# A change to a kernel

A Trainium2 kernel in raw Bass. Each change is traced through the code before it is run; then its result is given, and at the end why.

## The inputs

From the reference program:

~~~python
kernel_name = 'mk_perceiver_d1_seqx_r2_9a9650'
~~~

The reference program's inputs, by name, type and shape:

~~~text
x: float32 [16, 64, 512]
ctx_768: float32 [16, 1601, 384]
L0_xattn_ln1_g: float32 [512]
L0_xattn_ln1_b: float32 [512]
L0_xattn_ln2_g: float32 [384]
L0_xattn_ln2_b: float32 [384]
L0_xattn_Wq: float32 [512, 512]
L0_xattn_bq: float32 [512]
L0_xattn_Wk: float32 [384, 512]
L0_xattn_bk: float32 [512]
L0_xattn_Wv: float32 [384, 512]
L0_xattn_bv: float32 [512]
L0_xattn_Wo: float32 [512, 512]
L0_xattn_bo: float32 [512]
L0_attn_Wq: float32 [512, 512]
L0_attn_bq: float32 [512]
L0_attn_Wk: float32 [512, 512]
L0_attn_bk: float32 [512]
L0_attn_Wv: float32 [512, 512]
L0_attn_bv: float32 [512]
L0_attn_Wo: float32 [512, 512]
L0_attn_bo: float32 [512]
L0_attn_rel_emb: float32 [1023, 32]
L0_ffn_W1: float32 [2048, 512]
L0_ffn_b1: float32 [2048]
L0_ffn_W2: float32 [512, 2048]
L0_ffn_b2: float32 [512]
~~~

## The kernel

This version passes the check below. Parts that the changes do not touch are left out, as marked.

~~~python
from contextlib import ExitStack
import concourse.bass as bass
from concourse import mybir
F32 = mybir.dt.float32
F16 = mybir.dt.float16
BF16 = mybir.dt.bfloat16
ALU = mybir.AluOpType
ACT = mybir.ActivationFunctionType
AX = mybir.AxisListType
P = 128
def build_program(nc, A, out, dump=None):
    B, L, D = A["x"].shape
    _, S, DC = A["ctx_768"].shape
    E = A["L0_xattn_Wq"].shape[1]
    ROWS = B * L
    NT = ROWS // P
    KD, KC, KE = D // P, DC // P, E // P
    FT = S // P
    TAIL = S - FT * P
    NJ = FT + 1
    GROUPS = [range(0, 4), range(4, 9), range(9, NJ)]
    NG = len(GROUPS)
    GROUP_OF = {j: g for g, js in enumerate(GROUPS) for j in js}
    BANKT = 512 // L
    SCALE = float(E) ** -0.5
    EPS = 1e-5
    ctx = ExitStack()
    with ctx:
        def sb(name, shape, dt=F32, stack=ctx):
            return stack.enter_context(nc.sbuf_tensor(name, shape, dt))
        def sem(name):
            return ctx.enter_context(nc.semaphore(name))
        bank = [ctx.enter_context(nc.psum_tensor(f"bank{i}", [P, 512], F32)) for i in range(2)]
        scores_ps = [ctx.enter_context(nc.psum_tensor(f"scores_ps{i}", [P, 1024], F32)) for i in range(2)]
        u_ps = ctx.enter_context(nc.psum_tensor("u_ps", [P, 512], F32))
        max_ps = ctx.enter_context(nc.psum_tensor("max_ps", [P, 512], F32))
        ones_f = sb("ones_f", [P, P])
        ident_f = sb("ident_f", [P, P])
        ident_h = sb("ident_h", [P, P], F16)
        ones_h = sb("ones_h", [P, P], F16)
        minus_half = sb("minus_half", [P, 16])
        x_sb = sb("x_sb", [P, NT, D])
        VEC = {}
        rows = 0
        for key, n in (("xattn_ln1_g", KD), ("xattn_ln1_b", KD), ("xattn_bq", KE), ("xattn_bk", KE),
                       ("xattn_ln2_g", KC), ("xattn_ln2_b", KC), ("xattn_bv", KE), ("attn_bq", KD),
                       ("attn_bk", KD), ("ffn_b1", A["L0_ffn_b1"].shape[0] // P)):
            VEC[key] = (rows, n)
            rows += n
        NVEC = rows
        vec = sb("vec", [P, NVEC])
        vec_s = sb("vec_s", [P, NVEC])
        def cols(key, c):
            return vec_s[:, VEC[key][0] + c:VEC[key][0] + c + 1]
        def col(key, c):
            return vec[:, VEC[key][0] + c:VEC[key][0] + c + 1]
        yT_all = sb("yT_all", [P, KD, ROWS])
        cT = yT_all[:, 0:KC, :]
        sel_b = sb("sel_b", [P, P], BF16)
        t_vec = sb("t_vec", [P, KE])
        u_const = sb("u_const", [P, KC])
        c_const = sb("c_const", [P, 1])
        sv_vec = sb("sv_vec", [P, KE])
        AREA = 173 * 1024 + 288
        area = sb("area", [P, AREA // 4])
        def carve(at, shape, dt=F32):
            size = 1
            for n in shape[1:]:
                size *= n
            size *= mybir.dt.size(dt)
            assert at % 4 == 0 and at + size <= AREA, (at, size)
            v = area[0:shape[0], at // 4:(at + size + 3) // 4]
            v = v if dt == F32 else v.bitcast(dt)
            if len(shape) > 2:
                letters = "abcde"[:len(shape) - 1]
                v = v.rearrange(f"p ({' '.join(letters)}) -> p {' '.join(letters)}", **{l: n for l, n in zip(letters[1:], shape[2:])})
            return v, at + (size + 3) // 4 * 4
        at = 0
        wq, at = carve(at, [P, KD, E])
        wk, at = carve(at, [P, KC, E])
        wqT, at = carve(at, [P, KE, D])
        wkT, at = carve(at, [P, KE, DC + 1])
        wqk, at = carve(at, [P, KD, DC + 1])
# ... lines 84 to 88 left out
        xwvo, at = carve(at, [P, KC, D])
# ... lines 90 to 94 left out
        xvo_bias, at = carve(at, [P, D])
# ... lines 96 to 98 left out
        H = D // A["L0_attn_rel_emb"].shape[1]
        DH = D // H
        HC = P // DH
        HP = H // 2
        REL = 2 * L
        MAXP = (A["L0_attn_rel_emb"].shape[0] + 1) // 2
        rows16, _ = carve(at, [P, 5, H])
        rel_rows, at = carve(at, [REL, HC, DH])
        relbd, at = carve(at, [P, HC, REL])
        xbo, at = carve(at, [P, D])
        abo, at = carve(at, [P, D])
        fb2, at = carve(at, [P, D])
        small, at = carve(at, [P, 64])
# ... lines 112 to 120 left out
        a_all, at = carve(at, [P, B, NPART * KC + 1, L], BF16)
# ... lines 122 to 137 left out
        mxa, at = carve(at, [P, L])
        mxb, at = carve(at, [P, L])
        mx, at = carve(at, [P, P])
        mq, at = carve(at, [L, 1])
        mbc, at = carve(at, [P, L])
        rz, at = carve(at, [P, L])
        at = 0
        awq, at = carve(at, [P, KD, D])
        awk, at = carve(at, [P, KD, D])
        awv, at = carve(at, [P, KD, D])
        awo, at = carve(at, [P, KD, D])
        assert at <= DENSE_KEPT
        at = DENSE_BIG
        w1T, at = carve(at, [P, KD, F], F16)
        w2T, at = carve(at, [P, KF, D], F16)
        c2T, at = carve(at, [P, KC, P])
        yn, at = carve(at, [P, D])
        yT, at = carve(at, [P, KD, P])
        q2T, at = carve(at, [P, KD, P])
        kbd, at = carve(at, [P, KD, 2, HC, L])
        vbd, at = carve(at, [P, HP, 2, 2, DH])
        anti_f, _ = carve(at, [P, P])
        gs, at = carve(at, [P, H, REL])
        rsk, at = carve(at, [P, H, L])
        early_wraw = [carve(at + i * WPIECE * 4, [P, WPIECE])[0] for i in range(2)]
        ssb, at = carve(at, [P, H, L])
        psb, at = carve(at, [P, H, L])
        ptT, at = carve(at, [P, HP, P])
        ctxT, at = carve(at, [P, KD, P])
        zn, at = carve(at, [P, D])
        zh, at = carve(at, [P, KD, P], F16)
        zl, at = carve(at, [P, KD, P], F16)
        wneg, _ = carve(at, [P, WPIECE], F16)
        wter = [carve(at + (i + 1) * WPIECE * 2, [P, WPIECE], F16)[0] for i in range(3)]
        gf, at = carve(at, [P, KF, P])
        gh, at = carve(at, [P, KF, P], F16)
        gl, at = carve(at, [P, KF, P], F16)
        xb2, at = carve(at, [P, D])
        ot, at = carve(at, [P, D])
        xc, at = carve(at, [P, D])
        zc, at = carve(at, [P, D])
        wraw = [None, None]
        for i in range(2):
            wraw[i], at = carve(at, [P, WPIECE])
        wraw += early_wraw
        def sm(a, n=1):
            return small[:, a:a + n]
        STAT1, MV1, VE1, RS1, STAT2, MV2, VE2, RS2 = 0, 6, 8, 9, 10, 16, 18, 19
        WSUM, WSCALE, WTHR, WNTHR, BMAX, FS, FINV, BEXP = 20, 28, 30, 32, 39, 40, 41, 42
        ksc = sm(48, KD)
        skew = nc.dram_tensor("skew", (P, H * REL), F32, kind="Internal").ap()
        ws, wr, ww = bank[0], bank[1], max_ps
        gbank = [scores_ps[1][:, 0:512], scores_ps[1][:, 512:1024]]
        names = """consts_ready ident_ready vec_loaded vec_T vec_ready wq_loaded wk_loaded
            ln_stat ln_aggr ln_var ln_rstd ln_done xT_ready yT_out prep_ps prep_out uc_ready a_fp32 a_part
            xvo_loaded wo_ps wo_out sel_ready raw_tail_zero bn_done aggr_done var_ready negmu_ready rstd_ready nb_ready xn_done hi_ready lo_ready
            tp_ready evac_done score_done max_a max_b max_tail max_all maxT_ready maxq_ready maxbc_ready maxbc_copied
            sub_done exp_done ph_ready pl_ready pv_done rz_ready c_ready out_stored
            dense_loaded rows_loaded abv_loaded zeros_done rel_ps rel_step ab_step wsum_done wthr_ready neg_done ter_done turned_w_ps turned_w
            small_done
            c2_ready o_ps o_taken yT_ps yT_taken q2_ps q2_taken k2_ps k2_taken v2_ps v2_taken
            g_ps g_taken g_stored r_loaded s_ps s_step clip_done radd_done rowmax_done rowsub_done rowexp_done rowsum_done
            inv_step pn_done pt_ps pt_taken ctx_ps ctx_taken ao_ps ao_taken zT_ps zh_taken zT_taken f_ps gelu_done
            gh_ready gl_ready0 gl_ready1 out_ps out_ready x1_step st1 ag1 va1 rs1 y_ready st2 ag2 va2 rs2 z_ready xb_ready
            xb2_ready stored ab2_step""".split()
        s = {n: sem(n) for n in names}
        raw_loaded = [[sem(f"raw_loaded{u}{g}") for g in range(NG)] for u in range(2)]
        x_loaded = [sem(f"x_loaded{h}") for h in range(2)]
        wsum_loaded = [sem(f"wsum_loaded{i}") for i in range(4)]
        wraw_loaded = [sem(f"wraw_loaded{i}") for i in range(4)]
        acur_loaded = [sem(f"acur_loaded{u}") for u in range(2)]
        ctx_in = A["ctx_768"]
        NAF = NPART * (KC + 1)
        tb = [scores_ps[0][:, 0:512], scores_ps[0][:, 512:1024], scores_ps[1][:, 0:512], scores_ps[1][:, 512:1024]]
        xb3 = [bank[0], bank[1], max_ps]
        OUT_WKT = KE
        OUT_WQT = OUT_WKT + KE
        OUT_S = OUT_WQT + KE
        OUT_T = OUT_S + KE
        OUT_QK = OUT_T + KD
        OUT_UC = OUT_QK + 1
        OUT_C = OUT_UC + 1
        XVO_TURNED, XVO_ROW = KE, KE + KC + 1
        WO_OUT = KE
        XVO_EARLY = KE + 2
        EXTRA = {0: ("fold", 0, tb[2], ("a_fp32", KC + 1)),
                 2: ("fold", 1, tb[3], ("a_fp32", KC + 1)),
                 4: ("xvo", XVO_EARLY, u_ps, ("wo_out", WO_OUT + XVO_EARLY - 2)),
                 6: ("fold", 2, tb[2], ("a_fp32", NAF + 1)),
                 8: ("xvo", XVO_EARLY + 1, tb[3], ("a_fp32", NAF + 2)),
                 10: ("fold", 3, u_ps, ("wo_out", WO_OUT + XVO_EARLY)),
                 12: ("xvo", XVO_EARLY + 2, tb[2], ("a_fp32", NAF + 3))}
        FBANK = [wr, ww, wr, ww]
        TURN_AT = [{"k": [0], "relative": [1, 2], "values": [3]},
                   {"scores": [4], "xattn_o": [5], "y_turn": [6], "q": [7], "k": [8], "relative": [9], "att_turn": [10, 11],
                    "values": [12], "att_values": [13], "att_o": [14, 15]}]
        W_BUF = [0, 1, 2, 3, 0, 1, 0, 1]
        W_BEFORE = {4: 0, 5: 1, 6: 4, 7: 5}
        NW = 8
        def w_piece(i):
            if i < NW // 2:
                return A["L0_ffn_W1"].rearrange("(c p) e -> p c e", p=P)[:, 4 * i:4 * i + 4, :]
            return A["L0_ffn_W2"].rearrange("(c p) e -> p c e", p=P)[:, i - 4:i - 3, :]
        def before(k, u):
            return (k, 0) if u == 1 else (k - 1, 1)
        def after(k, u):
            return (k, 1) if u == 0 else (k + 1, 0)
        def turned(u, j):
            return bank[(u + j) % 2][:, 0:KC * P].bitcast(F16).rearrange("p (h c k) -> p h c k", h=2, c=KC)
        PV_AT = {j: (2, [j + 5]) for j in range(8)}
        PV_AT |= {9: (1, [0, 1]), 10: (1, [2]), 11: (1, [3]), 12: (1, [4])}
        def back(k, u, d):
            return (k, u) if d == 0 else back(*before(k, u), d - 1)
        def at_least(eng, semaphore, value):
            if not (isinstance(value, int) and value <= 0):
                eng.wait_ge(semaphore, value)
        def wait_alone(eng, semaphore, value):
# ... lines 255 to 257 left out
        def rows(t):
            return slice(t * P, (t + 1) * P) if isinstance(t, int) else bass.ds(t * P, P)
# ... lines 260 to 272 left out
        def _(sp):
            sp.dma_start(wk[:, :, :], A["L0_xattn_Wk"].rearrange("(c p) e -> p c e", p=P)).then_inc(s["wk_loaded"], 16)
            sp.dma_start(wq[:, :, :], A["L0_xattn_Wq"].rearrange("(c p) e -> p c e", p=P)).then_inc(s["wq_loaded"], 16)
            for key, (r, n) in VEC.items():
                sp.dma_start(vec_rows[r:r + n, :], A["L0_" + key].rearrange("(c p) -> c p", p=P)).then_inc(s["vec_loaded"], 16)
            for t in range(NT):
                sp.dma_start(x_sb[:, t, :], A["x"].rearrange("b l d -> (b l) d")[t * P:(t + 1) * P, :]).then_inc(x_loaded[t // (NT // 2)], 16)
            def load_group(n, u, g):
# ... lines 281 to 283 left out
                sp.dma_start(raw[u][:, js[0]:js[-1] + 1, :], full[:, js[0]:js[-1] + 1, :]).then_inc(raw_loaded[u][g], 16)
                if g == NG - 1:
                    tail = ctx_in[n, FT * P:S, :] if isinstance(n, int) else ctx_in[bass.ds(n, 1), FT * P:S, :].squeeze(0)
                    sp.dma_start(raw[u][0:TAIL, FT, :], tail).then_inc(raw_loaded[u][g], 16)
            for g in range(NG):
                load_group(0, 0, g)
            sp.wait_ge(s["prep_ps"], 2 * KE + KD + 4)
            sp.dma_start(xwv, A["L0_xattn_Wv"].rearrange("(c p) e -> p c e", p=P)).then_inc(s["xvo_loaded"], 16)
            sp.dma_start(xwo, A["L0_xattn_Wo"].rearrange("(c p) e -> p c e", p=P)).then_inc(s["xvo_loaded"], 16)
            sp.wait_ge(s["xT_ready"], NT)
            for g in range(NG):
                load_group(1, 1, g)
            def load_a(n, u):
                sp.dma_start(acur[u][:, :, :], a_all[:, n, :, :] if isinstance(n, int) else
                             a_all[:, bass.ds(n, 1), :, :].squeeze(1)).then_inc(acur_loaded[u], 16)
            sp.wait_ge(s["a_part"], NAF)
            load_a(0, 0)
            load_a(1, 1)
            def load_next(k, u, between=None):
                for g in range(NG):
                    wait_alone(sp, s["lo_ready"], NJ * 2 * k + NJ * u + GROUPS[g][-1] + 1)
# ... lines 305 to 307 left out
                wait_alone(sp, s["score_done"], NJ * 2 * k + NJ * (u + 1))
                load_a(2 * k + 2 + u, u)
            def load_for_sum(i):
                if i >= 4:
                    sp.wait_ge(s["wsum_done"], i - 3)
                src = w_piece(i)
                sp.dma_start(wsum_raw[:, i % 4, :].rearrange("p (c e) -> p c e", c=src.shape[1]), src).then_inc(wsum_loaded[i % 4], 16)
            load_next(0, 0)
            load_next(0, 1)
            sp.wait_ge(s["a_part"], 2 * NAF)
            sp.wait_ge(s["wo_ps"], XVO_ROW + 1)
            for i in range(4):
                load_for_sum(i)
            first_rel = MAXP - 1 - L
            for h in range(HC):
                sp.dma_start(rel_rows[:, h, :], A["L0_attn_rel_emb"][first_rel:first_rel + REL, :]).then_inc(s["rows_loaded"], 16)
            for dst, key in ((xbo, "xattn_bo"), (abo, "attn_bo"), (fb2, "ffn_b2")):
                sp.dma_start(dst, A["L0_" + key].partition_broadcast(P)).then_inc(s["rows_loaded"], 16)
            def more_for_sum(g):
                load_for_sum(4 + g)
                if g == NG - 1:
                    load_for_sum(NW - 1)
            load_next(1, 0, more_for_sum)
            load_next(1, 1)
            sp.wait_ge(s["wsum_done"], NW)
            for dst, key in ((awq, "attn_Wq"), (awk, "attn_Wk"), (awv, "attn_Wv"), (awo, "attn_Wo")):
                sp.dma_start(dst, A["L0_" + key].rearrange("(c p) e -> p c e", p=P)).then_inc(s["dense_loaded"], 16)
            with sp.Fori(2, B // 2 - 1) as k:
                load_next(k, 0)
                load_next(k, 1)
            sp.wait_ge(s["c_ready"], B)
            def load_w(i):
                if i in W_BEFORE:
                    sp.wait_ge(s["ter_done"], W_BEFORE[i] + 1)
                src = w_piece(i)
                sp.dma_start(wraw[W_BUF[i]].rearrange("p (c e) -> p c e", c=src.shape[1]), src).then_inc(wraw_loaded[W_BUF[i]], 16)
            for i in range(4):
                load_w(i)
            sp.wait_ge(s["xb_ready"], 1)
            sp.dma_start(abv, A["L0_attn_bv"].partition_broadcast(P)).then_inc(s["abv_loaded"], 16)
            for i in range(4, 6):
                load_w(i)
            def skew_store(t):
                at_least(sp, s["radd_done"], t)
                sp.wait_ge(s["g_taken"], KD * (t + 1))
                sp.dma_start(skew, gs.rearrange("p h r -> p (h r)")).then_inc(s["g_stored"], 16)
            def skew_load(t):
                sp.wait_ge(s["g_stored"], 16 * (t + 1))
                for v in range(2):
                    src = bass.AP(tensor=skew.tensor, offset=v * L * H * REL + L - 1, ap=[[H * REL - 1, L], [REL, H], [1, L]])
                    sp.dma_start(rsk[v * L:(v + 1) * L, :, :], src).then_inc(s["r_loaded"], 16)
            def store(t):
                wait_alone(sp, s["out_ready"], t + 1)
                sp.dma_start(out_rows[rows(t), :], ot).then_inc(s["stored"], 16)
            def dense(t, c1, c2, c3):
                if c1:
                    skew_store(t)
                    skew_load(t)
                if isinstance(t, int) and t == 0:
                    for i in range(6, NW):
                        load_w(i)
                if c3:
                    store(t - 2)
            run_dense(sp, dense)
            sp.wait_ge(s["stored"], 16 * NT)
        @block.gpsimd
        def _(pool):
            pool.memset(ones_f[:, :], 1.0).then_inc(s["consts_ready"], 1)
            pool.memset(minus_half[:, :], -0.5).then_inc(s["consts_ready"], 1)
            pool.wait_ge(s["consts_ready"], 2)
            pool.affine_select(out=ident_f[:, :], in_=ones_f[:, :], compare_op=ALU.is_equal, fill=0.0, base=0,
                               pattern=[[-1, P]], channel_multiplier=1).then_inc(s["ident_ready"], 1)
            pool.memset(sel_b[:, :], 0.0).then_inc(s["sel_ready"], 1)
            pool.wait_ge(s["sel_ready"], 1)
            for row in (0, 64, 96):
                pool.memset(sel_b[row:row + 1, :], 1.0).then_inc(s["sel_ready"], 1)
            pool.wait_ge(s["sel_ready"], 4)
            for i in range(4):
                sl = slice(NT // 2 * (i % 2), NT // 2 * (i % 2 + 1))
                pool.wait_ge(s["ln_var"], i + 1)
                pool.tensor_tensor(ln_r[:, sl], ln_ve[:, sl], minus_half[:, 0:NT // 2], ALU.pow).then_inc(s["ln_rstd"], 1)
            def rstd(k, u, g):
                n = 2 * k + u
                js = GROUPS[g]
                sl = slice(js[0], js[-1] + 1)
                pool.wait_ge(s["var_ready"], NG * n + g + 1)
                pool.tensor_tensor(rs[u][:, sl], ve[u][:, sl], minus_half[:, 0:len(js)], ALU.pow).then_inc(s["rstd_ready"], 1)
# ... lines 395 to 432 left out
            pool.wait_ge(s["rows_loaded"], 16 * (HC + 3))
# ... lines 434 to 441 left out
            def dense(t, c1, c2, c3):
# ... lines 443 to 446 left out
                if c2:
                    pw(VE2, RS2, t - 1, "va2", "rs2")
                    pool.wait_ge(s["ao_taken"], t)
                    at_least(pool, s["out_ready"], t - 1)
# ... lines 451 to 453 left out
        def _(act):
            act.wait_ge(s["ident_ready"], 1)
            act.copy(ident_h[:, :], ident_f[:, :]).then_inc(s["ident_ready"], 1)
            act.copy(ones_h[:, :], ones_f[:, :]).then_inc(s["ident_ready"], 1)
            act.wait_ge(s["vec_ready"], 2)
            for e in range(KE):
                act.wait_ge(s["prep_ps"], e + 1)
                act.copy(wkT[:, e, 0:DC], tb[e][:, 0:DC]).then_inc(s["prep_out"], 1)
            for e in range(KE):
                act.wait_ge(s["prep_ps"], KE + e + 1)
                act.copy(wqT[:, e, :], tb[e]).then_inc(s["prep_out"], 1)
# ... lines 465 to 470 left out
            for c in range(KD):
                act.wait_ge(s["prep_ps"], 2 * KE + 3 + c)
                act.activation(wqk[:, c, :], tb[c][:, 0:DC + 1], ACT.Identity, bias=0.0, scale=col("xattn_ln1_g", c)).then_inc(s["prep_out"], 1)
            act.wait_ge(s["prep_ps"], 2 * KE + KD + 4)
            act.copy(u_const[:, :], u_ps[:, 8:8 + KC]).then_inc(s["prep_out"], 1)
            act.copy(c_const[:, :], u_ps[:, 16:17]).then_inc(s["prep_out"], 1)
            def rows_out(h):
                for t in range(NT // 2 * h, NT // 2 * (h + 1)):
                    act.wait_ge(s["xT_ready"], t + 1)
                    act.copy(yT_all[:, :, t * P:(t + 1) * P], xb3[t % 3][:, :].rearrange("p (c r) -> p c r", c=KD)).then_inc(s["yT_out"], 1)
            def parts_out(h, part, cs=range(KC + 1)):
                HB = 512 // L
                for c in cs:
                    act.wait_ge(s["a_fp32"], NAF * h + (KC + 1) * part + c + 1)
                    if c < KC:
                        dst = a_all[:, h * HB:(h + 1) * HB, KC * part + c, :]
                        act.copy(dst, a_f[:, c, :].rearrange("p (b l) -> p b l", l=L)).then_inc(s["a_part"], 1)
                    else:
                        r = slice((0, 64, 96)[part], P)
                        act.copy(a_all[r, h * HB:(h + 1) * HB, NPART * KC, :],
                                 a_f[r, c, :].rearrange("p (b l) -> p b l", l=L)).then_inc(s["a_part"], 1)
            def xvo_out(i, src):
# ... lines 493 to 496 left out
                elif i <= XVO_TURNED:
                    act.copy(wvT[:, i - 1, :], src[:, 0:DC]).then_inc(s["wo_out"], 1)
# ... lines 499 to 501 left out
                else:
                    act.copy(xvo_bias, src[:, :]).then_inc(s["wo_out"], 1)
# ... lines 504 to 517 left out
            def high_part(k, u, j):
# ... lines 519 to 521 left out
                at_least(act, s["pv_done"], NJ * (n - 2) + j + 1 if not isinstance(n, int) or n >= 2 else 0)
                act.copy(xh[u][0:m, j, :], raw[u][0:m, j, :]).then_inc(s["hi_ready"], 1)
# ... lines 524 to 527 left out
            def p_high(k, u):
                n = 2 * k + u
                act.wait_ge(s["exp_done"], n + 1)
                act.copy(ph[u][:, :, :], pf[u][:, :, :]).then_inc(s["ph_ready"], 1)
# ... lines 532 to 560 left out
            step(1, 1, extra=3)
            with act.Fori(2, B // 2 - 1) as k:
                step(k, 0)
                step(k, 1)
            step(B // 2 - 1, 0)
            step(B // 2 - 1, 1)
            exps(B // 2 - 1, 1)
            p_high(B // 2 - 1, 1)
            def gelus(t, f4s):
                for f4 in f4s:
                    act.wait_ge(s["f_ps"], 4 * t + f4 + 1)
                    if f4 % 2 == 0:
                        at_least(act, s["gl_ready%d" % (f4 // 2)], t)
                    for f in range(4):
                        act.activation(gf[:, 4 * f4 + f, :], FBANK[f4][:, f * P:(f + 1) * P], ACT.Gelu, bias=col("ffn_b1", 4 * f4 + f),
                                       scale=1.0).then_inc(s["gelu_done"], 1)
            def row_exp(t):
                act.wait_ge(s["rowsub_done"], t + 1)
                act.activation(psb, ssb, ACT.Exp, bias=0.0, scale=1.0).then_inc(s["rowexp_done"], 1)
            def pt_out(t):
                for i in range(2):
                    act.wait_ge(s["pt_ps"], 2 * t + i + 1)
                    at_least(act, s["ctx_ps"], 2 * t)
                    act.copy(ptT[:, 4 * i:4 * i + 4, :].rearrange("p a b -> p (a b)"), gbank[i]).then_inc(s["pt_taken"], 1)
            def yT_out(t):
                act.wait_ge(s["yT_ps"], t + 1)
                at_least(act, s["v2_ps"], t)
                act.copy(yT.rearrange("p a b -> p (a b)"), ws[:, :]).then_inc(s["yT_taken"], 1)
            def q_out(t):
                act.wait_ge(s["q2_ps"], t + 1)
                for m in range(KD):
                    act.activation(q2T[:, m, :], wr[:, m * P:(m + 1) * P], ACT.Identity, bias=col("attn_bq", m), scale=1.0).then_inc(s["q2_taken"], 1)
            def k_out(t):
                if isinstance(t, int) and t == 0:
                    act.wait_ge(s["zeros_done"], 2)
                    act.wait_ge(s["small_done"], 1)
                act.wait_ge(s["k2_ps"], t + 1)
                for m in range(KD):
                    for h in range(HC):
                        act.activation(kbd[h * DH:(h + 1) * DH, m, :, h, :],
                                       ww[h * DH:(h + 1) * DH, m * P:(m + 1) * P].rearrange("p (b j) -> p b j", b=2), ACT.Identity,
                                       bias=ksc[h * DH:(h + 1) * DH, m:m + 1], scale=DH ** -0.5).then_inc(s["k2_taken"], 1)
            def g_out(t, cs):
                for c in cs:
                    act.wait_ge(s["g_ps"], KD * t + c + 1)
                    if c == cs[0]:
                        at_least(act, s["g_stored"], 16 * t)
                    act.copy(gs[:, HC * c:HC * (c + 1), :].rearrange("p a b -> p (a b)"), gbank[c % 2]).then_inc(s["g_taken"], 1)
            def z_out(t):
                act.wait_ge(s["zT_ps"], t + 1)
                at_least(act, s["f_ps"], 4 * t)
                act.copy(zh.rearrange("p a b -> p (a b)"), ww[:, :]).then_inc(s["zh_taken"], 1)
            def turned_out(t, place):
                if not isinstance(t, int) or t > 1:
                    return
                for g in TURN_AT[t].get(place, []):
                    act.wait_ge(s["turned_w_ps"], g + 1)
                    i, half = g // 2, g % 2
                    src = u_ps[:, :].bitcast(F16)
                    if i < NW // 2:
                        act.copy(w1T[:, 2 * half:2 * half + 2, 4 * i * P:4 * (i + 1) * P], src.rearrange("p (o f) -> p o f", o=2)).then_inc(s["turned_w"], 1)
                    else:
                        act.copy(w2T[:, 8 * half:8 * half + 8, (i - 4) * P:(i - 3) * P], src.rearrange("p (f o) -> p f o", f=8)).then_inc(s["turned_w"], 1)
            def dense(t, c1, c2, c3):
                turned_out(t, "scores")
                turned_out(t, "xattn_o")
                if c3:
                    z_out(t - 2)
                    gelus(t - 2, range(3))
                if c1:
                    yT_out(t)
                turned_out(t, "y_turn")
                if c3:
                    gelus(t - 2, [3])
                if c2:
                    row_exp(t - 1)
                if c1:
                    q_out(t)
                    turned_out(t, "q")
                    k_out(t)
                    turned_out(t, "k")
                    g_out(t, range(KD))
                turned_out(t, "relative")
                if c2:
                    pt_out(t - 1)
                for place in ("att_turn", "values", "att_values", "att_o"):
                    turned_out(t, place)
            run_dense(act, dense)
        @block.tensor
        def _(pe):
            pe.wait_ge(s["ident_ready"], 3)
            pe.wait_ge(s["vec_loaded"], 16 * len(VEC))
            pe.transpose(max_ps[:, 0:NVEC], vec_rows[:, :], ident_f[0:NVEC, 0:NVEC]).then_inc(s["vec_T"], 1)
            pe.wait_ge(s["wk_loaded"], 16)
            for e in range(KE):
                for c in range(KC):
                    ins = pe.transpose(tb[e][:, c * P:(c + 1) * P], wk[:, c, e * P:(e + 1) * P], ident_f[:, :])
                ins.then_inc(s["prep_ps"], 1)
            pe.wait_ge(s["wq_loaded"], 16)
            for e in range(KE):
                pe.wait_ge(s["prep_out"], e + 1)
                for c in range(KD):
                    ins = pe.transpose(tb[e][:, c * P:(c + 1) * P], wq[:, c, e * P:(e + 1) * P], ident_f[:, :])
                ins.then_inc(s["prep_ps"], 1)
            pe.wait_ge(s["vec_ready"], 2)
            for n, (w, vec_key, kk) in enumerate(((wk, "xattn_ln2_b", KC), (wq, "xattn_ln1_b", KD))):
                for e in range(KE):
                    for c in range(kk):
                        ins = pe.matmul(u_ps[:, KE * n + e:KE * n + e + 1], w[:, c, e * P:(e + 1) * P], col(vec_key, c),
                                        start=(c == 0), stop=(c == kk - 1))
                ins.then_inc(s["prep_ps"], 1)
            pe.wait_ge(s["prep_out"], OUT_S)
            for c in range(KD):
                for e in range(KE):
                    ins = pe.matmul(tb[c][:, 0:DC + 1], wqT[:, e, c * P:(c + 1) * P], wkT[:, e, :], start=(e == 0), stop=(e == KE - 1))
                ins.then_inc(s["prep_ps"], 1)
            pe.wait_ge(s["prep_out"], OUT_T)
            for m in range(KC):
                for e in range(KE):
                    ins = pe.matmul(u_ps[:, 8 + m:9 + m], wkT[:, e, m * P:(m + 1) * P], t_vec[:, e:e + 1], start=(e == 0), stop=(e == KE - 1))
            ins.then_inc(s["prep_ps"], 1)
            for e in range(KE):
                ins = pe.matmul(u_ps[:, 16:17], t_vec[:, e:e + 1].to_broadcast([P, P]), wkT[:, e, DC:DC + 1], start=(e == 0), stop=(e == KE - 1))
            ins.then_inc(s["prep_ps"], 1)
            def turn_rows(h):
                for t in range(NT // 2 * h, NT // 2 * (h + 1)):
                    pe.wait_ge(s["ln_done"], NT + t + 1)
                    at_least(pe, s["yT_out"], t - 2)
# ... lines 689 to 725 left out
            for m in range(KC + 1):
                fold(0, m, tb[m])
            turn_rows(1)
            pe.wait_ge(s["yT_out"], NT)
            for i in range(XVO_EARLY):
                at_least(pe, s["wo_out"], WO_OUT + i - 2 if i >= 2 else 0)
                xvo(i, (u_ps, max_ps)[i % 2])
            def turn(k, u, j):
                n, m = 2 * k + u, P if j < FT else TAIL
                pe.wait_ge(s["lo_ready"], NJ * n + j + 1)
                at_least(pe, s["evac_done"], NJ * n + j - 1)
# ... lines 737 to 741 left out
            def scores(k, u, j):
                n, m = 2 * k + u, P if j < FT else TAIL
                if j == 0:
# ... lines 745 to 750 left out
                    at_least(pe, s["sub_done"], n - 1)
                    pe.wait_ge(acur_loaded[u], 16 * (k + 1))
                if j % BANKT == 0:
                    w = min(BANKT, NJ - j)
                    o = scores_ps[u][:, j * L:(j + w) * L].rearrange("p (t q) -> p t q", t=w)
# ... lines 756 to 758 left out
                for c in range(KC):
                    for h, parts in ((0, range(3)), (1, range(2))):
                        for part in parts:
                            ins = pe.matmul(scores_ps[u][0:m, j * L:(j + 1) * L], xT[(u + j) % 2][:, h, c, 0:m],
# ... lines 763 to 772 left out
            def products(k, u, js):
                n = 2 * k + u
                if js[0] == 0:
                    pe.wait_ge(s["pl_ready"], n + 1)
                    at_least(pe, s["c_ready"], n)
# ... lines 778 to 818 left out
            def small_sums():
                pe.wait_ge(s["rel_step"], 1)
                pe.wait_ge(s["rows_loaded"], 16 * (HC + 3))
                pe.matmul(wr[:, 0:REL], rel_rows.rearrange("r h d -> r (h d)"), anti_f[:, :], start=True, stop=True).then_inc(s["rel_ps"], 1)
# ... lines 823 to 825 left out
                pe.transpose(gbank[0][0:1, 0:P], sm(BMAX), ident_f[:, :]).then_inc(s["rel_ps"], 1)
                pe.wait_ge(s["ab_step"], 2)
                pe.matmul(gbank[1][:, 0:2], ones_f[0:1, :], small[0:1, 44:46], start=True, stop=True).then_inc(s["rel_ps"], 1)
            def turn_w(t, place):
                if not isinstance(t, int) or t > 1:
                    return
                for g in TURN_AT[t].get(place, []):
                    i, half = g // 2, g % 2
                    pe.wait_ge(s["ter_done"], i + 1)
                    at_least(pe, s["turned_w"], g)
# ... lines 836 to 839 left out
            def xattn_o(t):
                pe.wait_ge(s["c2_ready"], t + 1)
                at_least(pe, s["ao_taken"], t - 1)
# ... lines 843 to 845 left out
            def att_scores(t):
                pe.wait_ge(s["k2_taken"], KD * HC * (t + 1))
                pe.wait_ge(s["q2_taken"], KD * (t + 1))
                at_least(pe, s["ctx_taken"], 4 * t)
                for c in range(KD):
                    for v in range(2):
                        ins = pe.matmul(scores_ps[0][v * L:(v + 1) * L, c * HC * L:(c + 1) * HC * L], q2T[:, c, v * L:(v + 1) * L],
# ... lines 853 to 866 left out
            def att_turn(t):
                pe.wait_ge(s["pn_done"], t + 1)
                for i in range(2):
                    for q in range(4):
                        hp = 4 * i + q
                        ins = pe.transpose(gbank[i][:, q * P:(q + 1) * P], psb[:, 2 * hp:2 * hp + 2, :].rearrange("p a b -> p (a b)"), ident_f[:, :])
                    ins.then_inc(s["pt_ps"], 1)
            def y_turn(t):
                pe.wait_ge(s["y_ready"], t + 1)
                for c in range(KD):
                    ins = pe.transpose(ws[:, c * P:(c + 1) * P], yn[:, c * P:(c + 1) * P], ident_f[:, :])
                ins.then_inc(s["yT_ps"], 1)
            def ffn_out(t, half):
                pe.wait_ge(s["gl_ready%d" % half], t + 1)
                if half == 0:
                    at_least(pe, s["out_ready"], t)
                for f in range(KF // 2 * half, KF // 2 * (half + 1)):
                    for g in (gh, gl):
                        ins = pe.matmul(u_ps[:, :], g[:, f, :], w2T[:, f, :], start=(f == 0 and g is gh), stop=(f == KF - 1 and g is gl))
                if half == 1:
                    ins.then_inc(s["out_ps"], 1)
            def att_values(t):
                pe.wait_ge(s["pt_taken"], 2 * (t + 1))
                pe.wait_ge(s["v2_taken"], 4 * (t + 1))
                for i in range(2):
                    for q in range(4):
                        hp = 4 * i + q
                        ins = pe.matmul(scores_ps[0][:, hp * P:(hp + 1) * P], vbd[:, hp, :, :, :].rearrange("p a b c -> p (a b c)"), ptT[:, hp, :],
                                        start=True, stop=True)
                    ins.then_inc(s["ctx_ps"], 1)
            def q_or_k(t, dst, w, done, c3):
                pe.wait_ge(s["yT_taken"], t + 1)
                if c3:
                    pe.wait_ge(s["gelu_done"], KF * (t - 2) + (12 if w is awq else 16))
                for m in range(KD):
                    for c in range(KD):
                        ins = pe.matmul(dst[:, m * P:(m + 1) * P], w[:, c, m * P:(m + 1) * P], yT[:, c, :], start=(c == 0), stop=(c == KD - 1))
                ins.then_inc(s[done], 1)
            def att_o(t):
                pe.wait_ge(s["ctx_taken"], 4 * (t + 1))
                for c in range(KD):
                    ins = pe.matmul(ws[:, :], ctxT[:, c, :], awo[:, c, :], start=(c == 0), stop=(c == KD - 1))
                ins.then_inc(s["ao_ps"], 1)
            def relative(t):
                pe.wait_ge(s["q2_taken"], KD * (t + 1))
                at_least(pe, s["pt_taken"], 2 * (t - 1))
# ... lines 913 to 919 stand in the diff
                    ins = pe.matmul(wr[:, :], yT[:, c, :], awv[:, c, :], start=(c == 0), stop=(c == KD - 1))
                ins.then_inc(s["v2_ps"], 1)
            def z_turn(t):
                pe.wait_ge(s["z_ready"], t + 1)
                for c in range(KD):
                    ins = pe.transpose(ww[:, c * P:(c + 1) * P], zn[:, c * P:(c + 1) * P], ident_f[:, :])
                ins.then_inc(s["zT_ps"], 1)
            def dense(t, c1, c2, c3):
                if c2:
                    att_scores(t - 1)
                turn_w(t, "scores")
                if c3:
                    z_turn(t - 2)
                if c1:
                    xattn_o(t)
                if isinstance(t, int) and t == 0:
                    small_sums()
                turn_w(t, "xattn_o")
                if c3:
                    if isinstance(t, int) and t == 2:
                        pe.wait_ge(s["turned_w"], 2 * NW)
                    ffn_in(t - 2, range(3))
                if c1:
                    pe.wait_ge(s["o_taken"], t + 1)
                    y_turn(t)
                turn_w(t, "y_turn")
                if c3:
                    ffn_in(t - 2, [3])
                if c1:
                    if isinstance(t, int) and t == 0:
                        pe.wait_ge(s["small_done"], 1)
                    at_least(pe, s["v2_taken"], 4 * t)
                    q_or_k(t, wr, awq, "q2_ps", c3)
                    turn_w(t, "q")
                    q_or_k(t, ww, awk, "k2_ps", c3)
                    turn_w(t, "k")
                if c3:
                    ffn_out(t - 2, 0)
                if c1 and not c3:
                    values(t)
                if c1:
                    relative(t)
                turn_w(t, "relative")
                if c2:
                    if c1:
                        pe.wait_ge(s["g_taken"], KD * (t + 1))
                    att_turn(t - 1)
                turn_w(t, "att_turn")
                if c1 and c3:
                    values(t)
                turn_w(t, "values")
                if c2:
                    att_values(t - 1)
                turn_w(t, "att_values")
                if c3:
                    ffn_out(t - 2, 1)
                if c2:
                    att_o(t - 1)
                turn_w(t, "att_o")
            run_dense(pe, dense)
        @block.vector
        def _(dve):
            def stats(k, u, j):
                m, g = P if j < FT else TAIL, GROUP_OF[j]
                if j == GROUPS[g][0]:
                    dve.wait_ge(raw_loaded[u][g], (32 if g == NG - 1 else 16) * (k + 1))
                dve.bn_stats(st[u][0:m, j, :], raw[u][0:m, j, :]).then_inc(s["bn_done"], 1)
            def gather(k, u, j):
                n, m = 2 * k + u, P if j < FT else TAIL
                if isinstance(n, int):
                    dve.wait_ge(s["bn_done"], NJ * n + j + 1)
                dve.bn_aggr(mv[u][0:m, j, :], st[u][0:m, j, :]).then_inc(s["aggr_done"], 1)
                if j == GROUPS[GROUP_OF[j]][-1]:
                    variances(k, u, GROUP_OF[j])
            def variances(k, u, g):
                n, js = 2 * k + u, GROUPS[g]
                sl = slice(js[0], js[-1] + 1)
                dve.wait_ge(s["aggr_done"], NJ * n + js[-1] + 1)
                dve.tensor_scalar(nb[u][:, sl], mv[u][:, sl, 0], -1.0, None, ALU.mult).then_inc(s["negmu_ready"], 1)
                dve.tensor_scalar(ve[u][:, sl], mv[u][:, sl, 1], EPS, None, ALU.add).then_inc(s["var_ready"], 1)
            def early_stats():
                dve.wait_ge(s["raw_tail_zero"], 3)
                for j in range(NJ - 1):
                    stats(0, 0, j)
                for j in range(NJ - 2):
                    gather(0, 0, j)
            dve.wait_ge(s["vec_T"], 1)
            dve.tensor_copy(vec[:, :], max_ps[:, 0:NVEC]).then_inc(s["vec_ready"], 1)
            dve.tensor_scalar(vec_s[:, :], max_ps[:, 0:NVEC], SCALE, None, ALU.mult).then_inc(s["vec_ready"], 1)
# ... lines 1009 to 1040 left out
            def weights(h, c, src):
                dve.wait_ge(s["uc_ready"], (KC + 1) * h + c + 1)
                at_least(dve, s["a_part"], NAF * h)
# ... lines 1044 to 1048 left out
            def leave(h, part, cs=range(KC + 1)):
                HB = 512 // L
                for c in cs:
                    dve.wait_ge(s["a_part"], NAF * h + (KC + 1) * (part - 1) + c + 1)
                    r = slice(0, P) if c < KC else slice((0, 64, 96)[part], P)
# ... lines 1054 to 1056 left out
            for c in range(KC + 1):
                weights(0, c, tb[c])
            for part in range(1, NPART):
                leave(0, part)
            def evacuate(k, u, j, taken):
# ... lines 1062 to 1065 left out
                at_least(dve, s["score_done"], NJ * n + j - 1)
                dve.tensor_copy(xT[(u + j) % 2][:, :, :, 0:m], turned(u, j)[:, :, :, 0:m]).then_inc(s["evac_done"], 1)
            def tiles_of(u, lo, hi):
                return scores_ps[u][:, lo * L:hi * L].rearrange("p (t q) -> p q t", q=L)
# ... lines 1070 to 1073 left out
            def max_rest(k, u):
# ... lines 1075 to 1078 left out
                dve.tensor_tensor(mxb[0:TAIL, :], mxb[0:TAIL, :], scores_ps[u][0:TAIL, FT * L:NJ * L], ALU.max).then_inc(s["max_tail"], 1)
# ... lines 1080 to 1090 left out
            def subtract_max(k, u):
                n = 2 * k + u
                dve.wait_ge(s["maxbc_copied"], n + 1)
                at_least(dve, s["pl_ready"], n - 1)
                dve.tensor_tensor(pf[u][:, :, :], scores_ps[u][:, 0:NJ * L].rearrange("p (t q) -> p t q", q=L),
# ... lines 1096 to 1147 left out
            def small_values():
                dve.wait_ge(s["rel_ps"], 3)
                dve.tensor_reduce(small[0:1, 44:45], gbank[0][0:1, 0:P], AX.X, ALU.max).then_inc(s["inv_step"], 1)
                dve.tensor_reduce(small[0:1, 45:46], gbank[0][0:1, 0:P], AX.X, ALU.max).then_inc(s["inv_step"], 1)
                dve.wait_ge(s["inv_step"], 2)
                dve.tensor_scalar(ksc[:, :], vec[:, VEC["attn_bk"][0]:VEC["attn_bk"][0] + KD], DH ** -0.5, None, ALU.mult).then_inc(s["ab_step"], 1)
# ... lines 1154 to 1161 left out
                link2(dve.tensor_scalar(sm(BEXP), gbank[1][:, 0:1], float(D), None, ALU.add))
# ... lines 1163 to 1165 left out
                link2(dve.memset(relbd, 0.0))
                for h in range(HC - 1):
                    link2(dve.tensor_copy(relbd[h * DH:(h + 1) * DH, h, :], wr[h * DH:(h + 1) * DH, 0:REL]))
                dve.tensor_copy(relbd[(HC - 1) * DH:, HC - 1, :], wr[(HC - 1) * DH:, 0:REL]).then_inc(s["small_done"], 1)
            def ternary(i):
                dve.wait_ge(s["wthr_ready"], 2)
                dve.wait_ge(wraw_loaded[W_BUF[i]], 16 * (W_BUF[:i + 1].count(W_BUF[i])))
                at_least(dve, s["ter_done"], i)
                dve.tensor_scalar(wneg, wraw[W_BUF[i]], sm(WNTHR + i // 4), None, ALU.is_lt).then_inc(s["neg_done"], 1)
                dve.wait_ge(s["neg_done"], i + 1)
                at_least(dve, s["turned_w_ps"], 2 * (i - 2))
# ... lines 1177 to 1181 left out
            def c2(t):
                at_least(dve, s["o_ps"], t)
# ... lines 1184 to 1194 left out
            def softmax_a(t):
                dve.wait_ge(s["s_ps"], t + 1)
                at_least(dve, s["rowexp_done"], t)
                dve.tensor_scalar(ssb.rearrange("p a b -> p (a b)"), scores_ps[0][:, :], 1e5, -1e5, ALU.min, ALU.max).then_inc(s["clip_done"], 1)
                dve.wait_ge(s["clip_done"], t + 1)
# ... lines 1200 to 1225 left out
            def x2(t):
                dve.wait_ge(s["x1_step"], t + 1)
                dve.wait_ge(s["ao_ps"], t + 1)
                at_least(dve, s["xb2_ready"], t)
# ... lines 1230 to 1232 left out
            def gelu_parts(t, half):
                sl = slice(KF // 2 * half, KF // 2 * (half + 1))
                dve.wait_ge(s["gelu_done"], KF * t + KF // 2 * (half + 1))
                if half == 0:
                    at_least(dve, s["out_ps"], t)
# ... lines 1238 to 1241 left out
            def ctx_out(t):
                dve.wait_ge(s["ctx_ps"], 2 * (t + 1))
                pv = scores_ps[0][:, :].rearrange("p (hc two r) -> p two hc r", two=2, r=P)
# ... lines 1245 to 1248 left out
            def v_out(t):
                dve.wait_ge(s["v2_ps"], t + 1)
                src = wr[:, :].rearrange("p (hp v d) -> p hp v d", v=2, d=DH)
                bias = abv.rearrange("p (hp v d) -> p hp v d", v=2, d=DH)
                for v in range(2):
                    for b2 in range(2):
                        r = slice(b2 * L, (b2 + 1) * L)
# ... lines 1256 to 1260 left out
            def result(t):
                dve.wait_ge(s["out_ps"], t + 1)
                dve.wait_ge(s["xb2_ready"], t + 1)
                at_least(dve, s["stored"], 16 * t)
# ... lines 1265 to 1320 left out
~~~

## The check

Each version is built for the chip and then run in the instruction-level simulator with its race detector on. The run must end, and the outputs must be finite and agree with the reference within bounds. A version can fail by a data race, a semaphore race, a deadlock, NaN or inf, wrong values, a read of memory that it has not written, or a refusal by the build. The simulator fills memory that was never written with NaN and refuses most reads of bytes that still belong to an earlier tile.

## Change 1, to the kernel above

~~~diff
--- before.py
+++ after.py
@@ -913,7 +913,10 @@
                 for c in range(KD):
                     if c >= 2:
                         pe.wait_ge(s["g_taken"], KD * t + c - 1)
-                    pe.matmul(gbank[c % 2], q2T[:, c, :], relbd.rearrange("p h r -> p (h r)"), start=True, stop=True).then_inc(s["g_ps"], 1)
+                    for h in range(HC):
+                        r = slice(h * DH, (h + 1) * DH)
+                        ins = pe.matmul(gbank[c % 2][:, h * REL:(h + 1) * REL], q2T[r, c, :], relbd[r, h, :], start=True, stop=True)
+                    ins.then_inc(s["g_ps"], 1)
             def values(t):
                 pe.wait_ge(s["q2_taken"], KD * (t + 1))
                 for c in range(KD):
~~~

### Trace

1. One hunk, in `relative(t)` on TensorE. The single matmul `gbank[c % 2] <- q2T[:, c, :], relbd` becomes a loop over `h` of `HC` matmuls. Each writes `gbank[c % 2][:, h*REL:(h+1)*REL]` from `q2T[r, c, :]` and `relbd[r, h, :]` with `r = slice(h*DH, (h+1)*DH)`. `g_ps` is incremented by the last matmul only. It touches the two banks of `scores_ps[1]`, `q2T`, `relbd`, `g_ps` and, unchanged, `g_taken`.

2. Sizes. `act.copy(wqT[:, e, :], tb[e])` copies 512 columns, so D = 512 and KD = 4. `hp = 4 * i + q` over i < 2, q < 4 gives HP = 8, H = 16, DH = 32, HC = 4. `v * L` for v in 0, 1 spans 128 partitions, so L = 64 and REL = 128. HC × REL = 512 fp32, one 2 KiB bank, which agrees with the old whole-bank output `gbank[c % 2]`.

3. The loop by hand for c = 0, into `gbank[0]`:
h = 0: partitions 0–31, columns 0–127.
h = 1: partitions 32–63, columns 128–255.
h = 2: partitions 64–95, columns 256–383.
h = 3: partitions 96–127, columns 384–511.
c = 1 and 3 repeat this in `gbank[1]`, c = 2 in `gbank[0]`. Each stationary operand is [32, 128], each moving operand [32, 128], each output [128, 128] starting at PSUM partition 0.

4. Do the values change? `small_values` does `memset(relbd, 0.0)`, then copies `relbd[h*DH:(h+1)*DH, h, :]`. The old matmul summed 128 rows, of which only rows `r` were nonzero in block h. The new one sums those 32 rows, so the arithmetic is equal. Every new read is a subset of the old reads, written by `q_out` and `small_values` and covered by `pe.wait_ge(s["q2_taken"], KD * (t + 1))` and `pe.wait_ge(s["small_done"], 1)`.

5. Does `start=True` on h = 1 spoil h = 0? The Trainium skill, "PSUM — Partial Sum Buffer", states that the first-matmul flag clears the written bits of the bank and leaves the data. No matmul here accumulates, and the four column ranges are disjoint and fill 0–511, so `g_out` reads a fully written bank.

6. Are the operands legal? The Trainium skill, "TensorE: Matmul & The Clock Gate", states that the row tile position follows the start partition of both operands, at 0, 32, 64 or 96, and the column position follows the output's start partition. `q2T[r, ...]` and `relbd[r, ...]` share the slice `r`, starting at 0, 32, 64, 96, and the output starts at 0. The positions are (0,0), (32,0), (64,0), (96,0), all in the listed set. It also states that matmuls start and end in program order, which makes the single increment on h = 3 a completion signal for all four.

7. Semaphore counts. `g_ps` still rises once per c: 1 to 4 at t = 0, and 4t+1 to 4t+4 at tile t. `g_out` waits for `KD * t + c + 1`, which matches: 4 for c = 3 at t = 0, and 4·NT at the last tile. Reuse of a bank at c = 2 waits for `g_taken >= KD*t + 1`, the copy of c = 0. At c = 3 it waits for `KD*t + 2`. Cross-engine order on `gbank` is as before, and no wait was removed.

8. Can the neighbours on TensorE collide with each other? From step 6, the four matmuls of one c sit in four different row tiles. From step 3, all four write partitions 0–127 of the same bank, so they share all four quadrants. No wait stands between them: the loop body holds only the matmul, and h = 0, 1, 2 carry no increment. Matmuls in distinct row groups run concurrently, with starts a few nanoseconds apart, so program order does not keep their writes apart in time.

9. The Trainium skill, "PSUM — Partial Sum Buffer", states that different row tiles cannot access one bank at the same time and that software must synchronise them. It reports the collision error for two such writes into one bank and quadrant at four or more fp32 columns per matmul, and each matmul here writes 128. Disjoint columns do not help, since the unit of conflict is bank × quadrant. The old matmul used the full 128 rows, one instruction per bank. The matmuls in `att_scores` read `q2T[:, c, ...]` and `kbd[:, c, ...]` over all 128 partitions, so they share one row tile, a different case.

10. Weighing. Values, initialisation, operand positions and semaphore counts all close. The one fault is the unordered pair h = 0 and h = 1 at t = 0, c = 0, writing `gbank[0]` from row tiles 0 and 32. It is present on every schedule and comes before anything reads the result. A refusal at build is the lesser possibility, as the tile positions are legal. The forecast is a PSUM bank conflict reported as a data race.

Verdict before the run: it fails with a data race (chance of passing: 17 in 100).

### Result

The version failed with a data race.

~~~text
PsumBankConflict: PSUM bank conflict (core 0): PE WRITE(scores_ps1) and the earlier PE WRITE(scores_ps1) both use PSUM bank 4, partitions 0-31, and nothing orders them: the earlier instruction is PE instruction #6969 and engine PE is only synchronized with PE instructions through #6940. PSUM collision: two Tensor Engine matmuls from different row tiles (stationary operands at SBUF partitions 0 and 32, tiling mode 32x128) write the same PSUM bank quadrant (partitions 0-127 and 0-127) without ordering. The PE array runs different row tiles of one tiling mode concurrently; on trn2 this is NRT error 1004 (PSUM_COLLISION) at 4 or more fp32 columns per matmul and silently wrong sums at 1-2 columns.
Prior Instruction I-5175 :  PE Matmult wait:S[q2_taken]>=4 out=[dt.float32@scores_ps1_set:[[1024, 128], [1, 128]]] in=[dt.float32@area_set+10888:[[44360, 32], [1, 128]], dt.float32@area_set+22600:[[44360, 32], [1, 128]]] start_tensor_calc=True stop_tensor_calc=True tile_size=(32, 128) tile_position=(0, 0) 
Current Instruction I-5176 :  PE Matmult out=[dt.float32@scores_ps1_set+128:[[1024, 128], [1, 128]]] in=[dt.float32@area_set+1430536:[[44360, 32], [1, 128]], dt.float32@area_set+1442120:[[44360, 32], [1, 128]]] start_tensor_calc=True stop_tensor_calc=True tile_size=(32, 128) tile_position=(32, 0) 
~~~

## Trying a fix

Steps 8 and 9 found this fault. I-5175 is h = 0, tile (0, 0), and I-5176 is h = 1, tile (32, 0), at c = 0, both in bank 4. PE is synchronized only through #6940, before #6969, so each later h needs a completion wait.

~~~diff
--- before.py
+++ after.py
@@ -197,5 +197,5 @@
             small_done
             c2_ready o_ps o_taken yT_ps yT_taken q2_ps q2_taken k2_ps k2_taken v2_ps v2_taken
-            g_ps g_taken g_stored r_loaded s_ps s_step clip_done radd_done rowmax_done rowsub_done rowexp_done rowsum_done
+            g_ps g_step g_taken g_stored r_loaded s_ps s_step clip_done radd_done rowmax_done rowsub_done rowexp_done rowsum_done
             inv_step pn_done pt_ps pt_taken ctx_ps ctx_taken ao_ps ao_taken zT_ps zh_taken zT_taken f_ps gelu_done
             gh_ready gl_ready0 gl_ready1 out_ps out_ready x1_step st1 ag1 va1 rs1 y_ready st2 ag2 va2 rs2 z_ready xb_ready
@@ -916,6 +916,8 @@
                     for h in range(HC):
                         r = slice(h * DH, (h + 1) * DH)
+                        if h > 0:
+                            pe.wait_ge(s["g_step"], (HC - 1) * KD * t + (HC - 1) * c + h)
                         ins = pe.matmul(gbank[c % 2][:, h * REL:(h + 1) * REL], q2T[r, c, :], relbd[r, h, :], start=True, stop=True)
-                    ins.then_inc(s["g_ps"], 1)
+                        ins.then_inc(s["g_step" if h < HC - 1 else "g_ps"], 1)
             def values(t):
                 pe.wait_ge(s["q2_taken"], KD * (t + 1))
~~~

Each matmul after h = 0 now waits until the previous row tile has finished. With HC = 4, `g_step` rises three times per c, so the wait value is 12t + 3c + h, always reached by the matmul just before. `g_ps` keeps its count, and `g_taken` still guards bank reuse at c = 2 and 3. New risks are twelve more computed waits inside the dense loop and a further conflict hidden so far; both look small. Chance of passing: 87 in 100.

The patched version passed the check.

The run confirms that ordering the row tiles removes the conflict and that the `g_step` counts are reached; the patched version was not run on a chip. The patch cures the fault. It gives up the overlap of the row tiles that share a bank, and keeps the 32-row matmuls. "each later h needs a completion wait" is too strong: a separate bank for each row tile would also meet the rule.

## Why change 1 failed

The rule that decides is the one cited in step 9 from the Trainium skill: different row tiles must not write one bank quadrant at once, even in disjoint columns. Before the change, one 128-row matmul per bank protected these lines. A run on a chip would meet the fault too: the message gives error 1004 on trn2 at 4 or more fp32 columns per matmul, and each matmul writes 128.

The trace in hindsight. Steps 8 and 9 decided it. Step 10 named the reported pair, but "The one fault is the unordered pair h = 0 and h = 1" is too narrow: all four row tiles of every c were unordered. The result settles the doubt in step 10: the build accepted `tile_size=(32, 128)` and the program ran in the simulator. Step 2 inferred its sizes from printed uses; the message confirms DH = 32, REL = 128 and KD = 4. The patched version keeps the 32-row sums and passed, which bears out the equal arithmetic of step 4 within the check's bounds.

To carry over. When a full-height matmul is split into matmuls whose operands start at different 32-partition offsets, check the PSUM bank and quadrants of each output. Two row tiles of one tiling mode that write one bank quadrant with nothing ordering them can collide, even in disjoint columns.
